# A change to a kernel

A Trainium2 kernel in raw Bass. Each change is traced through the code before it is run; then its result is given, and at the end why.

## The inputs

From the reference program:

~~~python
kernel_name = 'mk_vit_tower_cls_d4_tok_img768_r4_22caa5'
~~~

The reference program's inputs, by name, type and shape:

~~~text
x: float32 [64, 3, 84, 84]
cls_tok: float32 [1, 1, 192]
L0_tok_conv_w: float32 [192, 3, 16, 16]
L0_tok_conv_b: float32 [192]
L0_tok_pos_table: float32 [1024, 192]
L0_attn_qA: float32 [192, 48]
L0_attn_qB: float32 [48, 192]
L0_attn_kA: float32 [192, 48]
L0_attn_kB: float32 [48, 192]
L0_attn_vA: float32 [192, 48]
L0_attn_vB: float32 [48, 192]
L0_attn_o_w: float32 [192, 192]
L0_ffn_gate_w: float32 [192, 32]
L0_ffn_gate_b: float32 [32]
L0_ffn_w1: float32 [32, 192, 768]
L0_ffn_b1: float32 [32, 768]
L0_ffn_w2: float32 [32, 768, 192]
L0_ffn_b2: float32 [32, 192]
L1_attn_qkv_w: float32 [2304, 192]
L1_attn_proj_w: float32 [192, 768]
L1_attn_proj_b: float32 [192]
L1_attn_tab_kv: float32 [30, 64]
L1_attn_tab_kh: float32 [30, 64]
L1_attn_tab_vv: float32 [30, 64]
L1_attn_tab_vh: float32 [30, 64]
L1_ffn_Wg: float32 [192, 8]
L1_ffn_W1: float32 [8, 192, 768]
L1_ffn_b1: float32 [8, 768]
L1_ffn_W2: float32 [8, 768, 192]
L1_ffn_b2: float32 [8, 192]
L2_attn_qkv_w: float32 [576, 192]
L2_attn_proj_w: float32 [192, 192]
L2_attn_proj_b: float32 [192]
L2_attn_rand_matrix: float32 [12, 16, 32]
L2_ffn_ln1_g: float32 [192]
L2_ffn_ln1_b: float32 [192]
L2_ffn_in_w: float32 [576, 192]
L2_ffn_in_b: float32 [576]
L2_ffn_out_w: float32 [192, 192]
L2_ffn_out_b: float32 [192]
L2_ffn_mlp_w1: float32 [192, 768]
L2_ffn_mlp_b1: float32 [768]
L2_ffn_mlp_w2: float32 [768, 192]
L2_ffn_mlp_b2: float32 [192]
L2_ffn_ln2_g: float32 [192]
L2_ffn_ln2_b: float32 [192]
L2_ffn_gate_w: float32 [4, 192]
L2_ffn_gate_b: float32 [4]
L2_ffn_exp_w1: float32 [4, 192, 768]
L2_ffn_exp_b1: float32 [4, 768]
L2_ffn_exp_w2: float32 [4, 768, 192]
L2_ffn_exp_b2: float32 [4, 192]
L3_attn_Wq: float32 [192, 192]
L3_attn_bq: float32 [192]
L3_attn_Wk: float32 [192, 192]
L3_attn_bk: float32 [192]
L3_attn_Wv: float32 [192, 192]
L3_attn_bv: float32 [192]
L3_attn_Wo: float32 [192, 192]
L3_attn_bo: float32 [192]
L3_ffn_g1: float32 [192]
L3_ffn_b1: float32 [192]
L3_ffn_g2: float32 [192]
L3_ffn_b2: float32 [192]
L3_ffn_Wr: float32 [192]
L3_ffn_br: float32 []
L3_ffn_Wq: float32 [192, 192]
L3_ffn_bq: float32 [192]
L3_ffn_Wk: float32 [192, 192]
L3_ffn_bk: float32 [192]
L3_ffn_Wv: float32 [192, 192]
L3_ffn_bv: float32 [192]
L3_ffn_Wo: float32 [192, 192]
L3_ffn_bo: float32 [192]
L3_ffn_Wm: float32 [192, 192]
L3_ffn_bm: float32 [192]
L3_ffn_W1: float32 [192, 768]
L3_ffn_bf1: float32 [768]
L3_ffn_W2: float32 [768, 192]
L3_ffn_bf2: float32 [192]
~~~

## The kernel

This version passes the check below. Parts that the changes do not touch are left out, as marked.

~~~python
import numpy as np
import concourse.bass as bass
from concourse import mybir
from contextlib import ExitStack
F32 = mybir.dt.float32
F32R = mybir.dt.float32r
I32 = mybir.dt.int32
ALU = mybir.AluOpType
ACT = mybir.ActivationFunctionType
AX = mybir.AxisListType
D = 192
DA = 128
DB = D - DA
IMG, SLOT = 64, 26
SIDE = 5
TOK = IMG * SLOT
# ... lines 17 to 27 left out
LOG2E = 1.4426950408889634
# ... lines 29 to 31 left out
        self.sem, self.at = sem, at
class Attention:
    def __init__(self, dram, kind, H, d, G, qk, qcol, vcol, C, dve_steps, scale=1.0, bias=None, vb=None, ob=None,
                 no=2, R=96, NC=2, low_rank=False, mix=False):
        self.dram, self.kind, self.H, self.d, self.G = dram, kind, H, d, G
        self.qk, self.qcol, self.vcol, self.C, self.dve_steps = qk, qcol, vcol, C, dve_steps
        self.scale, self.bias, self.vb, self.ob, self.no = scale, bias, vb, ob, no
        self.no_q = 4 if kind in ("performer", "causal") else NC
        self.R, self.NC, self.HCH, self.low_rank, self.mix = R, NC, H // NC, low_rank, mix
class Columns:
    def __init__(self, spec):
        self.at, self.n = {}, 0
        for name, width in spec:
            self.at[name] = (self.n, width)
            self.n += width
    def __getitem__(self, name):
        a, w = self.at[name]
# ... lines 49 to 55 stand in the diff
                     ("L2f_vb", 2), ("L3a_vb", 2), ("L3f_vb", 2),
                     ("L1_ob", 2), ("L2a_ob", 2), ("L2f_ob", 2), ("L3a_ob", 2), ("L3f_ob", 2),
                     ("ln_L2f1", 4), ("ln_L2f2", 4), ("ln_L3f1", 4), ("ln_L3f2", 4),
# ... lines 59 to 61 left out
ROW_COLS = Columns([("ones", 128), ("L0_gb", 64), ("L1_gb", 8), ("L2_gb", 8),
                    ("L3_br", 2), ("L2m_b2", D), ("L3_b2", D),
                    ("L3_bo", D), ("L3_bm", D)])
def vit_tower(nc, a, out, stop=99):
# ... lines 66 to 73 stand in the diff
        return signals[name]
    with ctx:
        h_tok = sb("h_tok", [128, TILES, D])
        y_tok = sb("y_tok", [128, TILES, D])
        n_tok = sb("n_tok", [128, TILES, D])
        feat = sb("feat", [128, 2, TOK])
# ... lines 80 to 83 left out
        shp = sb("shp", [128, SHAPE_COLS.n])
# ... lines 85 to 96 left out
        gw_hi, gw_lo = gw[:, :, 0:32], gw[:, :, 32:64]
# ... lines 98 to 134 left out
        q_t = sb("q_t", [128, 4 * 424], scope=at)
# ... lines 136 to 162 left out
        wide = sb("wide", [128, 8 * PLACES], scope=dp)
        slot_f = sb("slot_f", [128, TILES], scope=dp)
        slot = sb("slot", [128, TILES], I32, dp)
# ... lines 166 to 172 stand in the diff
                 "job_full", "job_used", "staged", "bd_zero", "bd_full", "bd_low", "qk_ready", "s_full", "s_used", "z_full", "p_full",
                 "px_full", "av_full", "av_used", "t_full", "t_used", "out_done", "bridge", "k_done",
                 "o_split", "it_dve", "holds", "root", "normed", "hi_full", "scale_full", "lo_full", "hi_step", "rel_table", "att_hi", "att_ready"]
        s = {n: signal(n) for n in names}
        route = {n: ctx.enter_context(nc.semaphore("route_" + n)) for n in
                 ("rows_clear", "tables", "counted", "ranked", "slots", "places", "rows_out", "x_turned", "x_kept", "up_full",
                  "hid_full", "h_turned", "h_kept", "y_full", "y_kept", "b_full", "b_used", "step")}
        mix = {n: ctx.enter_context(nc.semaphore("mix_" + n)) for n in
               ("early", "factors", "logits", "scores", "s_out", "s_in", "s_all", "ranked", "m_out", "m_all", "shares",
                "pooled", "raised", "added", "kept", "mixed", "step")}
        factors = {n: ctx.enter_context(nc.semaphore("factors_" + n)) for n in ("in", "out_in", "full", "moved")}
        wide_in = {n: ctx.enter_context(nc.semaphore("wide_" + n)) for n in
                   ("qkv", "out", "high", "low", "out_high", "out_ready")}
        tile = {n: ctx.enter_context(nc.semaphore("tile_" + n)) for n in ("updated", "stats", "mean")}
        made = {"updated": 0, "means": 0}
        v_clear = ctx.enter_context(nc.semaphore("v_clear"))
        early_in = {n: ctx.enter_context(nc.semaphore("early_in_" + n)) for n in ("L2_att", "L2_fat", "L3_fat")}
        clearings = [0]
        gate_w = ctx.enter_context(nc.semaphore("gate_w"))
        gates_so_far = [0]
        w_up_in = [ctx.enter_context(nc.semaphore(f"w_up_in{j}")) for j in range(4)]
        w_down_in = [ctx.enter_context(nc.semaphore(f"w_down_in{j}")) for j in range(4)]
        x_e_in = [ctx.enter_context(nc.semaphore(f"x_e_in{j}")) for j in range(PLACES // 4)]
        y_out = [ctx.enter_context(nc.semaphore(f"y_out{j}")) for j in range(4)]
        y_tok_in = [ctx.enter_context(nc.semaphore(f"y_tok_in{j}")) for j in range(4)]
# ... lines 198 to 205 left out
        def hold(eng):
            eng.sem_inc(s["holds"].sem, 1)
        def chain(eng, sig, n):
            def link(ins):
                ins.then_inc(sig.sem, 1)
                n[0] += 1
                eng.wait_ge(sig.sem, n[0])
# ... lines 213 to 225 left out
        def bc(ap, shape):
            return ap.to_broadcast(shape)
# ... lines 228 to 317 left out
                nc.tensor.matmul(o[:, 0:SHAPE_COLS.n], shp[:, SHAPE_COLS["ident"]], shp[:, :], start=True, stop=True)
        def transpose_b(o, x):
            ident = shp[:, SHAPE_COLS["ident"]]
# ... lines 321 to 329 left out
        def features_phase(src, *others, ln=None, norm_of=None, plain=False, keep=None, gate=None, clear=False, ahead_of="attention"):
# ... lines 331 to 343 left out
            ident = shp[:, SHAPE_COLS["ident"]]
# ... lines 345 to 348 left out
            def tensor(pe):
                for i, (t0, n) in enumerate(TBLK):
                    if norm_of is not None and i in on_dve:
                        pe.wait_ge(s["t_used"].sem, b["t_used"] + 2 + on_dve.index(i))
# ... lines 353 to 359 left out
                    ins.then_inc(s["t_full"].sem, 1)
# ... lines 361 to 365 left out
            def scalar(act):
# ... lines 367 to 379 left out
                def high(i):
                    t0, n = TBLK[i]
                    act.wait_ge(s["t_full"].sem, b["t_full"] + i + 1)
# ... lines 383 to 423 left out
            def vector(dve):
                def normalise(i):
# ... lines 426 to 429 left out
                    ins.then_inc(s["t_used"].sem, 1)
                def scales():
                    dve.wait_ge(s["root"].sem, b["root"] + 1)
                    nc.vector.reciprocal(rstd[:, 2, :], rstd[:, 1, :]).then_inc(s["t_used"].sem, 1)
                    dve.wait_ge(s["t_used"].sem, b["t_used"] + 1)
# ... lines 435 to 440 left out
                for i, (t0, n) in enumerate(() if plain else TBLK):
# ... lines 442 to 445 left out
                    if ln:
                        nc.vector.tensor_copy(xa_hi[:, c], feat[:, 0, c]).then_inc(s["hi_step"].sem, 1)
# ... lines 448 to 462 left out
            def gpsimd(pool):
                if gate:
                    pool.wait_ge(gate_w, gate_at + 1)
                    nc.gpsimd.tensor_tensor(gw[:, :, g_n:2 * g_n], gate_raw, gw[:, :, 0:g_n].bitcast(F32),
                                            ALU.subtract).then_inc(gate_w, 1)
                if norm_of is not None:
                    pool.wait_ge(s["t_used"].sem, b["t_used"] + 1 + len(on_dve))
# ... lines 470 to 474 left out
            def blocks_clear(pool):
                pool.wait_ge(s["t_full"].sem, b["t_full"] + 4)
# ... lines 477 to 484 left out
        def five(o, wh, wl, xh, xl, xbt, w_first, start=True, stop=True):
            parts = [(wh[0], xh), (wh[0], xl), (wl[0], xh), (wh[1], xbt), (wl[1], xbt)]
            for n, (w, x) in enumerate(parts):
                l, r = (w, x) if w_first else (x, w)
                ins = nc.tensor.matmul(o, l, r, start=start and n == 0, stop=stop and n == 4)
            return ins
        def gates(E, g_col, gb_col, kind, plain=False):
# ... lines 492 to 497 left out
            n3 = [128, TILES, E]
            def v3(k):
                return gsc[:, k, 0:TILES * E].rearrange("p (t e) -> p t e", e=E)
            G = gate[:, :, 0:E]
# ... lines 502 to 524 left out
            def turn(pe):
                pe.wait_ge(s["job_full"].sem, b["job_full"] + 2)
                for q, (t0, nt) in enumerate(TURNED):
                    if q == 3:
                        pe.wait_ge(s["t_used"].sem, b["t_used"] + 1)
# ... lines 530 to 532 left out
                    ins.then_inc(s["t_full"].sem, 1)
            def turned(pe):
                pe.wait_ge(s["t_used"].sem, b["t_used"] + len(TURNED))
# ... lines 536 to 541 left out
            def keep_turned(act):
                for q, (t0, nt) in enumerate(TURNED):
                    act.wait_ge(s["t_full"].sem, b["t_full"] + q + 1)
                    nc.scalar.activation(gate_t[0:E, 128 * t0:128 * (t0 + nt)], bank[1 + q % 3][0:E, 0:128 * nt],
                                         ACT.Identity).then_inc(s["t_used"].sem, 1)
            def vector(dve):
# ... lines 548 to 557 left out
                mx = sml[:, 0:TILES]
# ... lines 559 to 599 left out
                dve.sem_inc(s["job_full"].sem, 1)
            return dict(tensor=(logits, turn, turned), scalar=(exponents, keep_turned), vector=vector)
        def expert_weights(E, dram, after, spread=False):
# ... lines 603 to 624 left out
        def split_weights(pool, b, e, j, i, before_low=None):
# ... lines 626 to 635 left out
            nc.gpsimd.tensor_tensor(w1_lo[j][:, :, :], r1, w1_hi[j][:, :, :].bitcast(F32),
                                    ALU.subtract).then_inc(s["w_split"].sem, 1)
            pool.wait_ge(s["w_split"].sem, b["w_split"] + 4 * e + 2)
            nc.gpsimd.tensor_tensor(w2[j][:, :, D:2 * D], r2, w2[j][:, :, 0:D].bitcast(F32),
                                    ALU.subtract).then_inc(s["w_split"].sem, 1)
        def experts_phase(E, dram, b1_col, b2_col, res, func, weights, gating=None, onto=None, stats_of=None):
# ... lines 642 to 758 left out
            def vector(dve):
# ... lines 760 to 768 left out
                def split(e, j, k):
# ... lines 770 to 775 left out
                    for m in range(HC):
# ... lines 777 to 782 left out
                        nc.vector.tensor_tensor(hid_lo[k % 2][:, m, 0:w], h,
                                                hid_hi[k % 2][:, m, 0:w].bitcast(F32),
                                                ALU.subtract).then_inc(s["h_split"].sem, 1)
# ... lines 786 to 831 left out
        def routed_phase(pack, b2_col, res, gating, next_load):
# ... lines 833 to 842 left out
            def sync(sp):
# ... lines 844 to 847 left out
                def up_weights(p):
                    w, src = w_e[p % 4], of_expert(p)
                    sp.dma_start(w[:, 0:HID], src[:, 0:HID]).then_inc(w_up_in[p % 4], 16)
                    sp.dma_start(w[0:DB + 1, HID:2 * HID], src[0:DB + 1, HID:2 * HID]).then_inc(w_up_in[p % 4], 16)
                def down_weights(p):
                    w, src = w_e[p % 4], of_expert(p)
                    sp.dma_start(w[:, 2 * HID:RAW], src[:, 2 * HID:RAW]).then_inc(w_down_in[p % 4], 16)
# ... lines 855 to 889 left out
            def tensor(pe):
# ... lines 891 to 907 left out
                ident = shp[:, SHAPE_COLS["ident"]]
# ... lines 909 to 972 left out
            def vector(dve):
# ... lines 974 to 979 left out
                dve.sem_inc(route["counted"], 1)
# ... lines 981 to 994 left out
                nc.vector.tensor_copy(place[:, :], place_f[:, :]).then_inc(route["places"], 1)
# ... lines 996 to 1046 left out
        def quantise_phase(x):
# ... lines 1048 to 1050 left out
            top, one, sc, inv = (sml[:, 150 + j:151 + j] for j in range(4))
            def tensor(pe):
                pe.wait_ge(s["dve_step"].sem, b["dve_step"] + 1)
                nc.tensor.transpose(bank[0][0:1, 0:128], top, shp[:, SHAPE_COLS["ident"]])\
                    .then_inc(s["t_full"].sem, 1)
# ... lines 1056 to 1058 left out
            def vector(dve):
                link = chain(dve, s["dve_step"], [b["dve_step"]])
                link(nc.vector.tensor_reduce(top, v, AX.X, ALU.max, apply_absolute_value=True))
                dve.wait_ge(s["t_full"].sem, b["t_full"] + 1)
# ... lines 1063 to 1081 left out
        s_row = o_f[0:1, 0:TOK]
# ... lines 1083 to 1096 left out
        def attention_weights(cfg, after, parts=False, cleared=False):
# ... lines 1098 to 1124 left out
            def gpsimd(pool):
                for m in () if cleared else pads[:-3]:
                    nc.gpsimd.memset(m.bitcast(F32) if m.dtype == F32R else m, 0.0)
                if not cleared:
                    pool.wait_ge(s["att_hi"].sem, b["att_hi"] + (2 if parts else 1))
                    nc.gpsimd.tensor_tensor(wp_lo[:, 0:cols], wp_raw[:, 0:cols], wp_hi[:, 0:cols].bitcast(F32),
                                            ALU.subtract).then_inc(s["pool_step"].sem, 1)
# ... lines 1132 to 1137 left out
            def low(dve):
                dve.wait_ge(s["att_hi"].sem, b["att_hi"] + 2)
                nc.vector.tensor_tensor(wp_lo[:, 0:cols], wp_raw[:, 0:cols], wp_hi[:, 0:cols].bitcast(F32),
                                        ALU.subtract).then_inc(s["pool_step"].sem, 1)
# ... lines 1142 to 1214 left out
        def attention(cfg, res, *others, stats_too=True):
            G, R, NC, HCH, H, d, no = cfg.G, cfg.R, cfg.NC, cfg.HCH, cfg.H, cfg.d, cfg.no
# ... lines 1217 to 1225 left out
            twice = 2 if cfg.kind == "causal" else 1
# ... lines 1227 to 1270 left out
            for name, i, g in turns(order):
# ... lines 1272 to 1275 left out
                elif name == "v":
                    jobs += [("v", G * i + g, v) for v in range(halves)]
                elif name == "scores" and rel_kind:
                    jobs.append(("rel", G * i + g, 0))
                elif name == "mass":
                    jobs.append(("mass", G * i + g, 0))
                elif name == "out":
                    jobs += [("out", i, 0), ("out", i, 1)]
            at = {job: y for y, job in enumerate(jobs)}
            last_qk = ("fq", 3) if cfg.kind == "performer" else ("qk", qk_order[-1])
            def added_back(i, g):
# ... lines 1287 to 1294 stand in the diff
            b = base(job_full=len(jobs), job_used=len(jobs), staged=3 * 16, bd_zero=1, bd_full=16, bd_low=32, k_done=NI, s_full=16,
                     s_used=16, z_full=16, p_full=16, px_full=16, av_full=16 * halves, av_used=16 * halves,
                     o_split=NI, it_dve=C * NI, qk_ready=4 * NI if cfg.kind == "causal" else 2 * NI, rel_table=5 * rel_kind, t_full=TILES, t_used=TILES)
            s_free, s_free_at = (s["z_full"], b["z_full"]) if cfg.kind == "softmax" else (s["s_used"], b["s_used"])
            heads = shp[0:R, SHAPE_COLS[{16: "head16", 32: "head32", 64: "head64"}[cfg.R // HCH]]]
            def w_part(w, k, c0, m):
                return w[:, k * cfg.C + c0:k * cfg.C + c0 + m]
            def w_pair(w, c0, m):
                return [w_part(w, 0, c0, m), w_part(w, 1, c0, m)]
            def qcols(c, i):
# ... lines 1305 to 1311 stand in the diff
            def bank_of(x):
                return bank[6 + x % 2]
            q_turned = spare[0:R, 0:2 * n]
            k_feat = spare[0:R, 0:4 * n]
            squares = spare[0:R, 4 * n:8 * n]
            mixed = wp_hi[:, NARROW:NARROW + 3 * n].rearrange("p (c n) -> p c n", c=3)
            k_flat = k_feat if cfg.kind == "performer" else k_t[0:R, :, :].rearrange("p c n -> p (c n)")
# ... lines 1319 to 1324 left out
            p_bd = [n_tok[:, :, :].rearrange("p t d -> p (t d)")[:, 104 * H * j:104 * H * (j + 1)]
# ... lines 1326 to 1331 left out
            def value_spots(j, h0, heads):
                part = value_cell(j, h0)[:, 0:1]
                return bass.AP(part.tensor, part.offset, [part.ap[0], [cell * in_cell, heads // in_cell],
                                                          [cell + d, in_cell], [1, d]])
            def sync(sp):
                sp.dma_start(early, a["earlier"].rearrange("m (t u) -> m t u", u=SLOT)).then_inc(mix["early"], 16)
                sp.wait_ge(mix["scores"], 4)
                sp.dma_start(turn_d[0:1, :], s_row).then_inc(mix["s_out"], 16)
# ... lines 1340 to 1386 left out
            def gpsimd(pool):
# ... lines 1388 to 1403 left out
                def blocks(t):
# ... lines 1405 to 1408 left out
                    for im in (2, 3):
                        r = slice(32 * im, 32 * im + 32)
                        nc.gpsimd.tensor_copy(p_bd[t % 2][r, :, SLOT * im:SLOT * im + SLOT],
                                              p_x[t % 2][r, 0:H, 0:SLOT]).then_inc(s["bd_low"].sem, 1)
                        pool.wait_ge(s["bd_low"].sem, b["bd_low"] + 2 * t + im - 1)
# ... lines 1414 to 1432 left out
            def tensor(pe):
                pe.wait_ge(s["att_ready"].sem, ready)
                def job(*name):
                    pe.wait_ge(s["job_used"].sem, b["job_used"] + at[name] - 1)
                    return bank_of(at[name])
                def used(*name):
                    pe.wait_ge(s["job_used"].sem, b["job_used"] + at[name] + 1)
                def scores(i, g):
                    t = G * i + g
                    pe.wait_ge(s_free.sem, s_free_at + t - 1)
                    if g == 0 and cfg.kind == "causal" and i == 0:
                        keep_clock(bank[4], 8)
# ... lines 1445 to 1450 stand in the diff
                        w = HCH * SLOT
                        for im in range(4):
                            m = SLOT * (4 * g + im)
                            q0 = qcols(c, i).start + m
                            ins = nc.tensor.matmul(o[32 * im:32 * im + 32, c * w:(c + 1) * w],
                                                   q_t[0:R, q0:q0 + 32], kx[:, :, m:m + SLOT],
                                                   start=True, stop=True)
                    ins.then_inc(s["s_full"].sem, 1)
                def rel_scores(i, g):
                    o = job("rel", G * i + g, 0)
                    for c in range(NC):
                        for im in range(4):
                            m = SLOT * (4 * g + im)
                            ins = nc.tensor.matmul(o[32 * im:32 * im + 32, 40 * c:40 * c + 40],
                                                   q_t[0:R, c * QW + m:c * QW + m + 32],
                                                   dat[0:R, DATA_COLS["tabk"]], start=True, stop=True)
                    ins.then_inc(s["job_full"].sem, 1)
                def mass(t):
                    pe.wait_ge(s["px_full"].sem, b["px_full"] + t + 1)
                    o = job("mass", t, 0)
                    for k in range(3):
                        ins = nc.tensor.transpose(o[:, 128 * k:128 * k + 128],
                                                  rel_a[:, 4 * k:4 * k + 4, :].rearrange("p h s -> p (h s)"),
                                                  shp[:, SHAPE_COLS["ident"]])
                    ins.then_inc(s["job_full"].sem, 1)
                def values(t, g):
                    used("v", t, halves - 1)
                    pe.wait_ge(s["bd_full"].sem, b["bd_full"] + t + 1)
# ... lines 1479 to 1485 stand in the diff
                        ob = bank[av_banks[unit % NA]]
                        if no == 2:
                            low_heads = H * 2 // 3
# ... lines 1489 to 1493 left out
                        else:
# ... lines 1495 to 1497 left out
                            for k in range(3):
# ... lines 1499 to 1502 left out
                                part = rel_mass[g][:, 128 * c:128 * c + 128].rearrange("p (b s) -> p b s", s=32)
# ... lines 1504 to 1517 left out
                def features(i, f):
                    first = 0 if f == "fq" else 2
                    pe.wait_ge(s["qk_ready"].sem, b["qk_ready"] + 2 * i + (1 if f == "fk" else 2))
                    for c in range(4):
# ... lines 1522 to 1526 left out
                        q0 = n * (first + c // 2)
# ... lines 1528 to 1536 left out
                def project_out(i):
                    if rel_kind and i == 0:
                        pe.wait_ge(wide_in["out_ready"], 1)
                    if cfg.mix and i == NI - 1:
                        pe.wait_ge(s_free.sem, s_free_at + 16)
                        keep_clock(bank[4], 10)
                    pe.wait_ge(s["o_split"].sem, b["o_split"] + i + 1)
                    for k in range(2):
                        o = job("out", i, k)[:, 0:n]
                        c0 = 64 * k
                        if no == 2:
                            ins = five(o, [wo(wp_hi, 0, c0), wo(wp_hi, 1, c0)], [wo(wp_lo, 0, c0), wo(wp_lo, 1, c0)],
                                       o_hi[:, 0:n], o_lo[:, 0:n], o_hi[:, n:2 * n], True, stop=not cfg.mix)
                            if cfg.mix:
                                five(o, [wo(wp_hi, 2, c0), wo(wp_hi, 3, c0)], [wo(wp_lo, 2, c0), wo(wp_lo, 3, c0)],
# ... lines 1552 to 1555 left out
                        else:
                            for f in range(no):
                                fc = slice(n * f, n * f + n)
                                nc.tensor.matmul(o, wo(wp_hi, f, c0), o_hi[:, fc], start=f == 0, stop=False)
                                nc.tensor.matmul(o, wo(wp_hi, f, c0), o_lo[:, fc], start=False, stop=False)
                                ins = nc.tensor.matmul(o, wo(wp_lo, f, c0), o_hi[:, fc], start=False,
                                                       stop=f == no - 1)
                        ins.then_inc(s["job_full"].sem, 1)
                def add_back(i, g):
                    used("out", i, 1)
# ... lines 1566 to 1572 stand in the diff
                def logits():
                    pe.wait_ge(mix["factors"], 1)
                    x_made(pe, x_at, TOK)
                    for j in range(4):
                        c = slice(n * j, n * j + n)
                        five(bank[j][0:2, 0:n], [gw_hi[:, 0, 0:2], gw_hi[:, 1, 0:2]],
                             [gw_lo[:, 0, 0:2], gw_lo[:, 1, 0:2]], xa_hi[:, c], xa_lo[:, c], xb[:, c], True)\
                            .then_inc(mix["logits"], 1)
                for name, i, g in turns(order):
                    if name in projected:
                        projections(i, projected[name])
                        if cfg.mix and name == "q" and i == 0:
# ... lines 1585 to 1587 left out
                    elif name == "v":
                        value_projection(G * i + g)
                    elif name == "mass":
                        mass(G * i + g)
                    elif name == "scores":
                        scores(i, g)
# ... lines 1594 to 1601 left out
            def scalar(act):
# ... lines 1603 to 1606 left out
                def projections(i, ys):
                    if cfg.kind == "causal" and i:
                        act.wait_ge(s["qk_ready"].sem, b["qk_ready"] + 4 * (i - 1) + parts.index(ys) + 1)
# ... lines 1610 to 1627 left out
                    if cfg.kind == "performer":
                        act.wait_ge(s["job_used"].sem, b["job_used"] + at["qk", i, qk_order[-1]] + 1)
                        for y in (2, 3, 0, 1):
                            ins = nc.scalar.activation(squares[:, n * y:n * y + n], k_t[0:R, y, 0:n], ACT.Square)
                            if y in (3, 1):
                                ins.then_inc(s["qk_ready"].sem, 1)
# ... lines 1634 to 1672 left out
                                         ACT.Exp, scale=cfg.scale).then_inc(s["p_full"].sem, 1)
                def values(i, g):
# ... lines 1675 to 1683 left out
                    for v in range(halves):
                        act.wait_ge(s["av_full"].sem, b["av_full"] + halves * t + v + 1)
                        src = bank[av_banks[(halves * t + v) % NA]][:, 0:104 * m].rearrange("p (c n) -> p c n", c=m)
# ... lines 1687 to 1692 left out
                        else:
                            ins = nc.scalar.activation(dst, src, ACT.Identity)
                        ins.then_inc(s["av_used"].sem, 1)
                def project_out(i):
                    for k in range(2):
                        o = job("out", i, k)[:, 0:n]
                        dst = feat[:, k, n * i:n * i + n]
                        if cfg.ob:
                            col = DATA_COLS.lo(cfg.ob) + k
                            ins = nc.scalar.activation(dst, o, ACT.Identity, bias=dat[:, col:col + 1])
                        else:
                            ins = nc.scalar.activation(dst, o, ACT.Identity)
                        ins.then_inc(s["job_used"].sem, 1)
                def scores():
                    for j in range(4):
                        act.wait_ge(mix["logits"], j + 1)
                        nc.scalar.activation(s_row[:, n * j:n * j + n], bank[j][0:1, 0:n], ACT.Sigmoid,
                                             bias=row[0:1, ROW_COLS.lo("L3_br"):ROW_COLS.lo("L3_br") + 1])\
                            .then_inc(mix["scores"], 1)
                exps = cfg.kind in ("softmax", "rel", "causal")
                for name, i, g in turns(order):
                    if name in projected:
                        projections(i, projected[name])
                        if cfg.mix and name == "q" and i == 0:
                            scores()
                    elif name in ("fq", "fk"):
                        features(i, name)
                    elif name == "v":
                        value_projection(G * i + g)
                    elif name == "bd":
                        blocks(G * i + g, g)
                    elif name == "mass":
                        mass(G * i + g, g)
# ... lines 1726 to 1733 left out
            def vector(dve):
# ... lines 1735 to 1744 left out
                def ranks():
# ... lines 1746 to 1748 left out
                    n3 = [IMG, h, SLOT]
# ... lines 1750 to 1776 left out
                def link(ins):
                    tick(ins)
                    dve.wait_ge(s["it_dve"].sem, done[0])
                def rope(i, part):
                    c = part % 2
                    x, xr = (q_t[0:R, qcols(c, i)], q_turned[:, n * c:n * c + n]) if part > 1 else \
                        (k_chunk(c), k_t[0:R, 2 + c, 0:n])
                    dve.wait_ge(s["job_used"].sem, b["job_used"] + at["qk", i, parts[part][1]] + 1)
                    cos = shp[0:R, SHAPE_COLS["cos"]].unsqueeze(1).to_broadcast([R, 4 * G, SLOT])
                    sin = shp[0:R, SHAPE_COLS["sin"]].unsqueeze(1).to_broadcast([R, 4 * G, SLOT])
# ... lines 1787 to 1811 stand in the diff
                def of_row(v, k):
                    c = SHAPE_COLS.lo("rowcol") + SIDE * v + k
# ... lines 1814 to 1822 stand in the diff
                        nc.vector.tensor_scalar(p_t[j][:, 0:H, 0:SLOT], sc, 1.0 / (2 * d), None, ALU.mult)\
# ... lines 1824 to 1832 stand in the diff
                        link(nc.vector.tensor_scalar(fixed, z, -127.0, 2.0 ** 23, ALU.max, ALU.mult))
                        dve.wait_ge(s["px_full"].sem, b["px_full"] + t - 1)
                        nc.vector.tensor_scalar(p_t[j][:, 0:H, 0:SLOT].bitcast(I32), fixed, 0x40000000, 0x7FFFFFFF,
                                                ALU.bitwise_xor, ALU.bitwise_and).then_inc(s["p_full"].sem, 1)
                        return
# ... lines 1838 to 1847 stand in the diff
                        dve.wait_ge(s["it_dve"].sem, done[0])
                        for k in range(SIDE + 1):
                            for v in range(2):
# ... lines 1851 to 1856 left out
                                x = rl[:, :, 10 * v + 5 - k:10 * v + 10 - k] if k < SIDE else \
                                    bc(rl[:, :, 10 * v:10 * v + 1], [128, 12, SIDE])
# ... lines 1859 to 1863 left out
                        s4 = sc[:, :, 1:SLOT].rearrange("p h (a c) -> p h a c", c=5)
                        m0 = m12[:, 2, :].unsqueeze(2)
                        link(nc.vector.tensor_tensor(m0, rl[:, :, 0:1], rl[:, :, 10:11], ALU.add))
                        nc.vector.tensor_tensor(z[:, :, 0:1], sc[:, :, 0:1], m0, ALU.add)
                        nc.vector.tensor_tensor(z4, s4, rel_u[:, 0, :, :].unsqueeze(3).to_broadcast(g4),
                                                ALU.add).then_inc(s["s_used"].sem, 1)
                        dve.wait_ge(s["s_used"].sem, b["s_used"] + t + 1)
# ... lines 1871 to 1878 stand in the diff
                    p = p_t[j][:, 0:H, 0:SLOT]
                    sm = m12[:, 2 + j, 0:H]
                    if cfg.kind == "performer":
                        dve.wait_ge(s["s_used"].sem, b["s_used"] + t + 1)
                    else:
                        dve.wait_ge(s["p_full"].sem, b["p_full"] + t + 1)
                    link(nc.vector.tensor_reduce(sm, p, AX.X, ALU.add))
# ... lines 1886 to 1888 left out
                    link(nc.vector.tensor_tensor(p, p, bc(sm.unsqueeze(2), n3), ALU.mult))
# ... lines 1890 to 1914 left out
                def split_result(i):
# ... lines 1916 to 1918 left out
                    dve.wait_ge(s["av_used"].sem, b["av_used"] + halves * G * (i + 1))
                    if cfg.mix:
# ... lines 1921 to 1927 left out
                        nc.vector.tensor_tensor(mixed[:, 1, :], feat[:, 0, n * i:n * i + n],
                                                mixed[:, 0, :].bitcast(F32), ALU.subtract)
                        nc.vector.tensor_tensor(mixed[64:128, 2, :], feat[64:128, 1, n * i:n * i + n],
                                                mixed[64:128, 2, :].bitcast(F32), ALU.subtract)
                    link(nc.vector.tensor_copy(o_hi[:, 0:no * n], o_f[:, 0:no * n]))
                    if no == 2:
                        nc.vector.tensor_tensor(o_hi[64:128, n:2 * n], o_f[64:128, n:2 * n],
                                                o_hi[64:128, n:2 * n].bitcast(F32), ALU.subtract)
                    m = n if no == 2 else no * n
                    nc.vector.tensor_tensor(o_lo[:, 0:m], o_f[:, 0:m], o_hi[:, 0:m].bitcast(F32), ALU.subtract)\
                        .then_inc(s["o_split"].sem, 1)
                def all_statistics(tiles):
                    for y in tiles:
                        statistics(dve, res, y, s["t_used"].sem, b["t_used"] + y + 1)
                    for y in tiles:
                        mean_of(dve, y, before)
# ... lines 1944 to 1950 stand in the diff
                for name, i, g in turns(dve_order):
                    if name == "spread":
                        for o in others if i == 0 else ():
# ... lines 1954 to 1961 left out
                    elif name == "shift":
                        shift(G * i + g, g)
# ... lines 1964 to 2050 left out
        def _(sp):
            sp.dma_start(low[:, :], a["L0_att_low"]).then_inc(factors["in"], 16)
            for dst, src in ((conv_w[:, :, :], a["conv_w"]), (conv_row[:, :], a["conv_row"])):
                sp.dma_start(dst, src).then_inc(s["conv_in"].sem, 16)
            for c in range(PIX // 128):
                sp.dma_start(pix[:, c, :], a["pixels"][:, c, :]).then_inc(pix_in[c], 16)
            for dst, src in loads:
                sp.dma_start(dst, src).then_inc(s["consts_in"].sem, 16)
# ... lines 2059 to 2069 left out
        def _(pool):
            for n in started:
                pool.sem_inc(signals[n].sem, START)
# ... lines 2073 to 2088 left out
def shape_pack():
    o = np.zeros((128, SHAPE_COLS.n), np.float32)
    p = np.arange(128)
    o[p, SHAPE_COLS.lo("ident") + p] = 1
# ... lines 2093 to 2098 stand in the diff
    r = np.arange(96)
    o[:96, SHAPE_COLS["cos"]] = np.cos(emb).T[r % 32]
    o[:96, SHAPE_COLS["sin"]] = (np.sin(emb).T * np.where(np.arange(32) < 16, -1, 1)[:, None])[r % 32]
    q = p % 32
    o[:, SHAPE_COLS["causal"]] = np.where(np.arange(SLOT)[None] > q[:, None], -BIG, 0)
# ... lines 2104 to 2107 left out
    o[:, SHAPE_COLS["halfnorm"]] = hn
    m = q - 1
    inside = (m >= 0) & (m < SIDE * SIDE)
    o[:, SHAPE_COLS.lo("outside")] = ~inside
# ... lines 2112 to 2157 left out
def layout(i):
# ... lines 2159 to 2193 left out
    rows = [0] + list(range(11, 20))
# ... lines 2195 to 2238 left out
    def twice(m):
# ... lines 2240 to 2254 left out
    arrays["earlier"] = np.tile((t[None, :] < t[:, None]).astype(f).reshape(1, -1), (IMG, 1))
# ... lines 2256 to 2269 left out
~~~

## The check

Each version is built for the chip and then run in the instruction-level simulator with its race detector on. The run must end, and the outputs must be finite and agree with the reference within bounds. A version can fail by a data race, a semaphore race, a deadlock, NaN or inf, wrong values, a read of memory that it has not written, or a refusal by the build. The simulator fills memory that was never written with NaN and refuses most reads of bytes that still belong to an earlier tile.

## Change 1, to the kernel above

~~~diff
--- before.py
+++ after.py
@@ -49,7 +49,7 @@
         return slice(a, a + w)
     def lo(self, name):
         return self.at[name][0]
-SHAPE_COLS = Columns([("ident", 128), ("head16", 6), ("head32", 3), ("head64", 2), ("cos", SLOT), ("sin", SLOT),
+SHAPE_COLS = Columns([("ident", 128), ("head16", 6), ("parity", 2), ("head32", 3), ("head64", 2), ("cos", SLOT), ("sin", SLOT),
                       ("causal", SLOT), ("halfnorm", D), ("rowcol", 10), ("outside", 1), ("order8", 8)])
 DATA_COLS = Columns([("L0_b1", 32 * HC), ("L2m_b1", HC), ("L2e_b1", 4 * HC), ("L3_b1", HC),
                      ("L2f_qb", 2), ("L2f_kb", 2), ("L3a_qb", 2), ("L3a_kb", 2), ("L3f_qb", 2), ("L3f_kb", 2),
@@ -66,8 +66,6 @@
     ctx = ExitStack()
     def sb(name, shape, dt=F32, scope=None):
         return (scope or ctx).enter_context(nc.sbuf_tensor(name, shape, dt))
-    def pb(name):
-        return ctx.enter_context(nc.psum_tensor(name, [128, 512], F32))
     signals = {}
     def signal(name, start=START):
         signals[name] = Signal(ctx.enter_context(nc.semaphore(name)), start)
@@ -166,7 +164,8 @@
         place_f = sb("place_f", [1, PLACES], scope=dp)
         place = sb("place", [1, PLACES], I32, dp)
         dp.close()
-        bank = [pb(f"bank{j}") for j in range(8)]
+        psum = ctx.enter_context(nc.psum_tensor("psum", [128, 8 * 512], F32))
+        bank = [psum[:, 512 * j:512 * j + 512] for j in range(8)]
         pix_in = [ctx.enter_context(nc.semaphore(f"pix_in{c}")) for c in range(PIX // 128)]
         names = ["consts_in", "conv_in", "phase_done", "dve_step", "act_step", "pool_step",
                  "w_in0", "w_in1", "w_split", "h_full", "h_act", "h_split", "y_full", "y_used", "att_in",
@@ -1287,8 +1286,19 @@
                 first, end = n * i // 128, n * (i + 1) // 128
                 middle = first + 2 if G == 4 else end
                 return range(first, middle) if g == 0 else range(middle, end)
-            av_banks, back_banks = ((0, 1), (2, 3)) if G == 4 else ((0, 1, 2), (3,))
+            tiled = cfg.kind in ("softmax", "log2", "causal")
+            pairs = 32 // d if tiled else 0
+            av_banks, back_banks = ((0, 1, 2), (3,)) if G == 2 else ((0, 1), (2, 2) if tiled else (2, 3))
             NA, NB = len(av_banks), len(back_banks)
+            def back_at(y):
+                x = 256 * (y % 2) if tiled else 0
+                return bank[back_banks[y % NB]][:, x:x + D]
+            def place(h):
+                c, x = divmod(h, HCH)
+                return (x // pairs * NC + c) * pairs + x % pairs if tiled else h
+            def score_banks(j):
+                w = NC * pairs * SLOT
+                return psum[:, 3 * 512:6 * 512].rearrange("p (r x) -> p r x", r=3)[:, :, 256 * j:256 * j + w]
             C = cfg.dve_steps
             x_at = x_from["lo_full"]
             before = claim("means") if stats_too else None
@@ -1305,7 +1315,7 @@
                 c += NC * (i % twice)
                 return slice(c * QW, c * QW + n)
             def key_rows(i, x, m):
-                x += H * (i % twice)
+                x += (NC * pairs if tiled else H) * (i % twice)
                 return k_x[0:R, x * n:(x + m) * n]
             def wo(w, k, c0):
                 return w[:, 2 * cfg.C + k * D + c0:2 * cfg.C + k * D + c0 + 128]
@@ -1445,6 +1455,20 @@
                     if g == 0:
                         pe.wait_ge(s["k_done"].sem, b["k_done"] + i + 1)
                         used(last_qk[0], i, last_qk[1])
+                    if tiled:
+                        for c in range(NC):
+                            kx = key_rows(i, c * pairs, pairs).rearrange("p (u n) -> p u n", n=n)
+                            w = pairs * SLOT
+                            for im in range(4):
+                                m = SLOT * (4 * g + im)
+                                q0 = qcols(c, i).start + m
+                                for r in range(3):
+                                    rows, x = slice(32 * r, 32 * r + 32), 256 * (g % 2) + c * w
+                                    ins = nc.tensor.matmul(bank[3 + r][32 * im:32 * im + 32, x:x + w],
+                                                           q_t[rows, q0:q0 + 32], kx[rows, :, m:m + SLOT],
+                                                           start=True, stop=True)
+                        ins.then_inc(s["s_full"].sem, 1)
+                        return
                     o = bank[4 + g % 2]
                     for c in range(NC):
                         kx = key_rows(i, c * HCH, HCH).rearrange("p (h n) -> p h n", n=n)
@@ -1479,7 +1503,7 @@
                     pe.wait_ge(s["bd_low"].sem, b["bd_low"] + 2 * (t + 1))
                     def product(o, h, strip, start, stop):
                         return nc.tensor.matmul(o[cell * strip:cell * strip + cell, :], value_cell(g % 2, h),
-                                                p_bd[g % 2][:, h, :], start=start, stop=stop)
+                                                p_bd[g % 2][:, place(h), :], start=start, stop=stop)
                     for v in range(halves):
                         unit = halves * t + v
                         pe.wait_ge(s["av_used"].sem, b["av_used"] + unit - NA + 1)
@@ -1566,7 +1590,7 @@
                     ident = shp[:, SHAPE_COLS["ident"]]
                     for y in added_back(i, g):
                         pe.wait_ge(s["t_used"].sem, b["t_used"] + y - NB + 1)
-                        o = bank[back_banks[y % NB]]
+                        o = back_at(y)
                         c = slice(128 * y, 128 * y + 128)
                         nc.tensor.transpose(o[:, 0:128], feat[:, 0, c], ident)
                         nc.tensor.transpose(o[:, 64:192], feat[:, 1, c], ident).then_inc(s["t_full"].sem, 1)
@@ -1787,25 +1811,19 @@
                     x3, xr3 = (v.rearrange("p (m s) -> p m s", s=SLOT) for v in (x, xr))
                     nc.vector.tensor_tensor(x3, x3, cos, ALU.mult)
                     link(nc.vector.tensor_tensor(xr3, xr3, sin, ALU.mult))
-                    ins = nc.vector.tensor_tensor(x, x, xr, ALU.add)
-                    link(ins)
-                    if part < 2:
-                        for h in range(HCH):
-                            ins = nc.vector.tensor_scalar(key_rows(i, c * HCH + h, 1), x, heads[:, h:h + 1], None,
-                                                          ALU.mult)
-                        ins.then_inc(s["qk_ready"].sem, 1)
-                    else:
-                        dve.sem_inc(s["qk_ready"].sem, 1)
+                    link(nc.vector.tensor_tensor(key_rows(i, c, 1) if part < 2 else x, x, xr, ALU.add))
+                    dve.sem_inc(s["qk_ready"].sem, 1)
                     if part == 3:
                         dve.sem_inc(s["k_done"].sem, 1)
                 def spread(i):
                     for c in range(NC):
                         last = ("fk", i, c) if cfg.kind == "performer" else ("qk", i, qk.index(("k", c)))
                         dve.wait_ge(s["job_used"].sem, b["job_used"] + at[last] + 1)
-                        for h in range(HCH):
-                            x = c * HCH + h
+                        for h in range(pairs if tiled else HCH):
+                            x = c * pairs + h if tiled else c * HCH + h
+                            mask = shp[0:R, SHAPE_COLS["parity"]] if tiled else heads
                             ins = nc.vector.tensor_scalar(key_rows(i, x, 1), k_chunk(c),
-                                                          heads[:, h:h + 1], None, ALU.mult)
+                                                          mask[:, h:h + 1], None, ALU.mult)
                     ins.then_inc(s["k_done"].sem, 1)
                 n3 = [128, H, SLOT]
                 outside = shp[:, SHAPE_COLS["outside"]]
@@ -1814,9 +1832,16 @@
                     return shp[:, c:c + 1]
                 def shift(t, g):
                     j = g % 2
-                    sc = bank[4 + j][:, 0:H * SLOT].rearrange("p (h s) -> p h s", s=SLOT)
                     z = z_t[j][:, 0:H, :]
                     mx = m12[:, j, 0:H]
+                    if tiled:
+                        n4 = [128, 3, NC * pairs, SLOT]
+                        sc = score_banks(j).rearrange("p r (h s) -> p r h s", s=SLOT)
+                        z_as, mx_as = z.rearrange("p (r h) s -> p r h s", r=3), mx.rearrange("p (r h) -> p r h", r=3)
+                        spread_out = mx_as.unsqueeze(3).to_broadcast(n4)
+                    else:
+                        sc = bank[4 + j][:, 0:H * SLOT].rearrange("p (h s) -> p h s", s=SLOT)
+                        z_as, mx_as, spread_out = z, mx, bc(mx.unsqueeze(2), n3)
                     dve.wait_ge(s["s_full"].sem, b["s_full"] + t + 1)
                     if cfg.kind == "performer":
                         dve.wait_ge(s["px_full"].sem, b["px_full"] + t - 1)
@@ -1824,9 +1849,9 @@
                             .then_inc(s["s_used"].sem, 1)
                         return
                     if cfg.kind == "log2":
-                        link(nc.vector.tensor_reduce(mx, sc, AX.X, ALU.max))
+                        link(nc.vector.tensor_reduce(mx_as, sc, AX.X, ALU.max))
                         link(nc.vector.tensor_scalar(mx, mx, LOG2E, None, ALU.mult))
-                        nc.vector.scalar_tensor_tensor(z, sc, LOG2E, bc(mx.unsqueeze(2), n3), ALU.mult,
+                        nc.vector.scalar_tensor_tensor(z_as, sc, LOG2E, spread_out, ALU.mult,
                                                        ALU.subtract).then_inc(s["s_used"].sem, 1)
                         dve.wait_ge(s["s_used"].sem, b["s_used"] + t + 1)
                         fixed = bits[:, :, :].bitcast(I32)
@@ -1838,10 +1863,10 @@
                     dve.wait_ge(s["p_full"].sem, b["p_full"] + t - 1)
                     src = sc
                     if cfg.kind == "causal":
-                        mask = shp[:, SHAPE_COLS["causal"]].unsqueeze(1).to_broadcast(n3)
-                        nc.vector.tensor_tensor(z, sc, mask, ALU.add).then_inc(s["s_used"].sem, 1)
+                        mask = shp[:, SHAPE_COLS["causal"]].unsqueeze(1).unsqueeze(1).to_broadcast(n4)
+                        nc.vector.tensor_tensor(z_as, sc, mask, ALU.add).then_inc(s["s_used"].sem, 1)
                         dve.wait_ge(s["s_used"].sem, b["s_used"] + t + 1)
-                        src = z
+                        src, z_as, mx_as, spread_out = z, z, mx, bc(mx.unsqueeze(2), n3)
                     if cfg.kind == "rel":
                         dve.wait_ge(s["job_used"].sem, b["job_used"] + at["rel", t, 0] + 1)
                         rl = rel[j]
@@ -1871,8 +1896,8 @@
                         link(nc.vector.tensor_tensor(z4, z4, rel_u[:, 1, :, :].unsqueeze(2).to_broadcast(g4),
                                                      ALU.add))
                         src = z
-                    link(nc.vector.tensor_reduce(mx, src, AX.X, ALU.max))
-                    nc.vector.tensor_tensor(z, src, bc(mx.unsqueeze(2), n3), ALU.subtract)\
+                    link(nc.vector.tensor_reduce(mx_as, src, AX.X, ALU.max))
+                    nc.vector.tensor_tensor(z_as, src, spread_out, ALU.subtract)\
                         .then_inc(s["z_full"].sem, 1)
                 def normalise(t, g):
                     j = g % 2
@@ -1944,7 +1969,7 @@
                 def add_back(i, g):
                     for y in added_back(i, g):
                         dve.wait_ge(s["t_full"].sem, b["t_full"] + y + 1)
-                        nc.vector.tensor_tensor(res[:, y, :], bank[back_banks[y % NB]][:, 0:D], res[:, y, :],
+                        nc.vector.tensor_tensor(res[:, y, :], back_at(y), res[:, y, :],
                                                 ALU.add).then_inc(s["t_used"].sem, 1)
                     if stats_too and i == NI - 1:
                         all_statistics(added_back(i, g))
@@ -2093,6 +2118,8 @@
     for name, d, rows in (("head16", 16, 96), ("head32", 32, 96), ("head64", 64, 128)):
         r = np.arange(rows)
         o[r, SHAPE_COLS.lo(name) + r // d] = 1
+    for u in range(2):
+        o[:, SHAPE_COLS.lo("parity") + u] = p // 16 % 2 == u
     inv = 1.0 / 10000.0 ** (np.arange(0, 32, 2, dtype=np.float32) / 32)
     f = np.outer(np.arange(SLOT, dtype=np.float32), inv).astype(np.float32)
     emb = np.concatenate([f, f], 1)
~~~

### Trace

1. Hunks, in order.
- `SHAPE_COLS` gains ("parity", 2) after head16, so later columns move by 2.
- `pb` goes. One PSUM tensor `psum` [128, 4096] is sliced into `bank[j]`, 512 fp32 columns each.
- `tiled` (softmax, log2, causal), `pairs = 32 // d`, bank tuples, `back_at`, `place`, `score_banks` are new.
- `key_rows` steps by `NC * pairs` when tiled.
- `scores` gets a tiled branch that writes banks 3, 4, 5.
- `product` indexes `p_bd` by `place(h)`.
- PE `add_back` writes `back_at(y)`.
- `rope` writes the key straight into `key_rows(i, c, 1)`; `spread` uses the parity mask.
- `shift` reads three banks through 4-D views; DVE `add_back` reads `back_at(y)`.
- `shape_pack` fills parity.

2. Column sum: 128+6+2+3+2+26+26+26+192+10+1+8 = 430. `keep_clock` writes `o[:,0:SHAPE_COLS.n]`, and 430 ≤ 512, so one bank still holds it. Parity is filled by `o[:, SHAPE_COLS.lo("parity") + u] = p // 16 % 2 == u` before any use.

3. PSUM total: 8 * 512 * 4 B = 16 KiB per partition, exactly eight banks. `bank[j][...]` slices a view instead of a tensor, and the slicing syntax is the same. No growth.

4. Head order. Take H = 12, d = 16, NC = 2, HCH = 6, pairs = 2. For h = 0: c = 0, x = 0, place 0. For h = 3: c = 0, x = 3, place (1*2+0)*2+1 = 5. For h = 11: c = 1, x = 5, place (2*2+1)*2+1 = 11. The scores matmul puts row strip r in bank 3+r at `c * w`, w = 52, pair member u at 26u, which is index r*4 + c*2 + u in `z.rearrange("p (r h) s -> p r h s", r=3)`. Head 3 of chunk 0 lies on rows 48 to 63: strip 1, u = 1, index 5. The printed `product` uses the same index. Layout agrees.

5. Does parity suit d = 32? With pairs = 1 only column 0 would be used, and it clears rows 16 to 31 of each strip. In `rope` kinds the key goes through `key_rows(i, c, 1)` without a mask, which is right for a 32-row head. A softmax or log2 layer with d = 32 would go through `spread` and lose half its rows. The cfg lines are left out, so this stays undecided.

6. Row tiles. The lhsT is `q_t[rows, q0:q0 + 32]` and the rhs `kx[rows, ...]`; both start at 32r, the output at 32*im. The Trainium skill's PSUM page forbids different row tiles in one bank at once. Here strip r always writes bank 3+r, so that hazard is met by design. K = 32, M = 32, N = 52 at most: legal.

7. `rope` counts. Each part has the same number of `link` calls: the add was linked before and is linked now. `qk_ready` gets one increment per part, now by `dve.sem_inc` after the wait inside `link`, so the written key is complete. With pairs = 1, NC = 2, the slots are c + 2*(i%2): 0, 1, then 2, 3. No overlap between neighbouring i.

8. `shift` operands: `score_banks(j)` is 3 banks by w columns from 256j. 256+104 = 360 ≤ 512. One PSUM tensor input per DVE instruction; the other inputs, `mx_as` and the mask, are SBUF. For causal, `src, z_as, mx_as, spread_out` return to 3-D before the reduce, so shapes match.

9. Do the two score buffers still lie in different banks? Before, g even used bank 4 and g odd bank 5. Now both use 3, 4, 5, columns 0 and 256. The PE wait is unchanged: `pe.wait_ge(s_free.sem, s_free_at + t - 1)`. At t = 1 it asks for s_free_at + 0, which holds at once. At t = 2 it asks for one free, that of tile 0. At t = 15 it asks for 14, tiles 0 to 13. So tile t's matmuls may run while DVE still reads tile t-1.

10. Follow t = 0 and 1. After `s_full` rises for tile 0, DVE starts `tensor_reduce(mx_as, sc, ...)` on banks 3 to 5, columns 0 to 103, all four quadrants. PE at tile 1 has `s_full` of its own still to write and needs no DVE increment from tile 0 here: `k_done` and `used(last_qk)` are only taken at g = 0. It writes bank 3+r, columns 256 on, the same quadrants. The bytes are disjoint, but the Trainium skill's PSUM page says a TensorE write and a VectorE read of one bank and quadrant at once collide, disjoint columns included, and that guards must go by bank. No printed line supplies that guard.

11. Same question for `back_at`. Tiled with G = 4 has `back_banks` = (2, 2), NB = 2, with y alternating columns 0 and 256 of bank 2. PE waits for `b["t_used"] + y - NB + 1`, so y = 1 waits for nothing of y = 0, and y = 2 waits for one add. DVE reads `back_at(0)` in bank 2 while PE transposes y = 1 into bank 2. Previously these were banks 2 and 3. This is the same unguarded pairing.

12. Bank 3 has another user: `logits()` writes `bank[j][0:2, 0:n]` for j up to 3, and ACT's `scores()` reads `bank[3][0:1, 0:n]`. Formerly the score tiles avoided it. Now strip 0 writes bank 3, partitions 0 to 31, columns 0 on. PE's waits are `k_done` and job_used of `last_qk`. ACT runs its q `projections` before `scores()`; if q comes last, neither wait covers the Sigmoid read of bank 3. The order of turns and which cfg has mix are left out, so this overlap of actual bytes is possible, not proven.

13. If G == 2 were tiled, back bank 3 would also meet strip 0; that cfg is not printed.

14. Ranking: the bank sharing of steps 10 and 11 follows from printed waits and recurs on every tiled layer; step 12 adds a possible overlap of actual bytes. Parity with d = 32 is only a conditional value fault. The arithmetic otherwise holds. The forecast is a PSUM conflict between PE writes and DVE reads, with some doubt whether accesses at disjoint columns are reported.

Verdict before the run: it fails with a data race (chance of passing: 36 in 100).

### Result

The version failed with a data race.

~~~text
PsumBankConflict: PSUM bank conflict (core 0): PE WRITE(psum) and the earlier DVE READ(psum) both use PSUM bank 3, partitions 0-31, and nothing orders them: the earlier instruction is DVE instruction #72 and engine PE is only synchronized with DVE instructions through #71.
Prior Instruction I-6268 : DVE TensorTensor wait:S[p_full]>=63 out=[dt.float32@z_t0_set:[[312, 128], [1, 156]]] in=[dt.float32@psum_set+1536:[[4096, 128], [512, 3], [1, 52]], dt.float32@shp_set+193:[[430, 128], [0, 3], [0, 2], [1, 26]]] op=AluOpType.add  update:S[s_used]++1
Current Instruction I-13565 :  PE Matmult wait:S[s_used]>=64 out=[dt.float32@psum_set+1792:[[4096, 32], [1, 26]]] in=[dt.float32@k_x_set+104:[[4992, 32], [1, 26]], dt.float32@q_t_set+104:[[1696, 32], [1, 32]]] start_tensor_calc=True stop_tensor_calc=True tile_size=(32, 32) tile_position=(0, 0) 
~~~

## Trying a fix

Steps 9 and 10: PE's matmul into bank 3 at `psum_set+1792` waits only for `s_used` 64, covering DVE through #71; #72 still reads from +1536. Tiled scores need one free more. `back_banks` (step 11) and the possible `logits` overlap (step 12) need their guards too.

~~~diff
--- before.py
+++ after.py
@@ -1289,5 +1289,5 @@
             tiled = cfg.kind in ("softmax", "log2", "causal")
             pairs = 32 // d if tiled else 0
-            av_banks, back_banks = ((0, 1, 2), (3,)) if G == 2 else ((0, 1), (2, 2) if tiled else (2, 3))
+            av_banks, back_banks = ((0, 1, 2), (3,)) if G == 2 else ((0, 1), (2,) if tiled else (2, 3))
             NA, NB = len(av_banks), len(back_banks)
             def back_at(y):
@@ -1450,5 +1450,7 @@
                 def scores(i, g):
                     t = G * i + g
-                    pe.wait_ge(s_free.sem, s_free_at + t - 1)
+                    pe.wait_ge(s_free.sem, s_free_at + t - (0 if tiled else 1))
+                    if tiled and cfg.mix and t == 0:
+                        pe.wait_ge(mix["scores"], 4)
                     if g == 0 and cfg.kind == "causal" and i == 0:
                         keep_clock(bank[4], 8)
~~~

Tile t's matmuls now wait for t frees, so DVE has finished reading tile t-1 in banks 3 to 5. `NB` becomes 1, so transpose y waits for add y-1 in bank 2. The new risk is a deadlock if the left-out `dve_order` puts work that needs later PE jobs before `shift` of tile t-1. Parity at d = 32 and a hidden user of bank 3 remain smaller doubts. Chance of passing: 77 in 100.

The patched version passed the check.

The pass confirms that the three edits together satisfy the check; none ran alone, and the patched version was not run on a chip. The score wait cures the reported fault. The text before the patch credits `s_used` 64 with covering DVE through #71, but the message does not say that: "through #71" sums up all that PE had waited for, and by step 9 the wait at t = 1 holds at once. It gives up writing tile t while DVE reads tile t-1, so the halves at columns 0 and 256 no longer buffer anything, as in bank 2. The `mix["scores"]` guard rests on left-out turns, so its need is unproven.

## Why change 1 failed

The deciding rule is the Trainium skill's PSUM page: a TensorE write and a VectorE read of one bank and quadrant collide even at disjoint columns. Before the change, `o = bank[4 + g % 2]` gave neighbouring tiles different banks, so a wait one free short was enough. Where the two accesses overlap in time, the page says, the chip raises `PSUM_COLLISION` and the reader mostly gets wrong data, so a chip can meet the same fault (not run).

The trace in hindsight. Steps 9 and 10 decided it: t = 1 asks for `s_free_at + 0`, and the guard must go by bank. Step 10 pictured `tensor_reduce` over 104 columns; the reported causal layer has an add over 52, with the same missing order.

Step 11's conflict, y = 1 against y = 0 in bank 2, follows from the printed waits but is not the one that the message reports. The patched version closes it with a single entry in `back_banks`. Step 12's overlap rests on left-out turns; the patched version guards against it without showing that it occurs. Step 5's parity doubt did not show as wrong values in the tested layers, since the patched version keeps those lines and passed.

To carry over. When a change merges two PSUM buffers that were in separate banks into column halves of one bank, recount each wait that relied on the separation: a writer one tile ahead of a reader on another engine can now collide with it, because the guard goes by bank and quadrant.
